# A change to a kernel

A Trainium2 kernel in raw Bass. Each change is traced through the code before it is run; then its result is given, and at the end why.

## The inputs

From the reference program:

~~~python
kernel_name = 'mk_decoder_preln_d1_seqx_r4_ae3bd0'
~~~

The reference program's inputs, by name, type and shape:

~~~text
x: float32 [8, 256, 256]
ctx_1024: float32 [8, 77, 256]
mask_BxSxS2_bk1: bool [8, 256, 77]
L0_attn_W_q: float32 [256, 256]
L0_attn_W_k: float32 [256, 256]
L0_attn_W_v: float32 [256, 256]
L0_attn_W_o: float32 [256, 256]
L0_xattn_W_Q: float32 [256, 1024]
L0_xattn_W_K: float32 [256, 1024]
L0_xattn_W_V: float32 [256, 1024]
L0_xattn_W_O: float32 [1024, 256]
L0_ffn_W_fc: float32 [1024, 256]
L0_ffn_b_fc: float32 [1024]
L0_ffn_A_fc: float32 [16, 256]
L0_ffn_B_fc: float32 [1024, 16]
L0_ffn_W_proj: float32 [256, 1024]
L0_ffn_b_proj: float32 [256]
L0_ffn_A_proj: float32 [16, 1024]
L0_ffn_B_proj: float32 [256, 16]
~~~

## The kernel

This version passes the check below. Parts that the changes do not touch are left out, as marked.

~~~python
from contextlib import ExitStack
import numpy as np
import concourse.bass as bass
from concourse import mybir
P = 128
F32 = mybir.dt.float32
F32R = mybir.dt.float32r
BF16 = mybir.dt.bfloat16
U8 = mybir.dt.uint8
ALU = mybir.AluOpType
ACT = mybir.ActivationFunctionType
AX_X = mybir.AxisListType.X
RMAX = bass.bass_isa.ReduceOp.max
EPS = 1e-5
QMAX = 127.0
ROUND = 12582912.0
NEG = -float(2.0 ** 100)
LORA_SCALE = 2.0
def decoder_layer(nc, x, ctxT, mask, wqT, wkT, wvT, woT, wQ, wK, wV, wO, wfcT, bfc, Afc, BfcT,
                  wpjT, bpj, Apj, BpjT, cos, sin, out):
    NB, T, D = x.shape
    QT = T // P
    KD = D // P
    H = 16
    DH = D // H
    HH = H // 2
    HI = DH // 2
    S2 = mask.shape[2]
    XD = wQ.shape[1]
    XM = XD // P
    DX = XD // H
    R = Afc.shape[0]
    F = wfcT.shape[1]
    FM = F // P
    PAIR = 2 * S2
    W = 256
    STK = 3 * DH
    SX = STK + 2
    SCALE = float(DH) ** -0.5
    XSCALE = float(DX) ** -0.5
    with ExitStack() as ctx:
        def sb(name, shape, dt=F32):
            return ctx.enter_context(nc.sbuf_tensor(name, shape, dt))
        def sem(name):
            return ctx.enter_context(nc.semaphore(name))
        bank = ctx.enter_context(nc.psum_tensor("banks", [P, 8, 512], F32))
        def halves(b, w=W):
            return bank[:, b, :].rearrange("p (a n) -> p a n", n=w)
# ... lines 49 to 92 left out
        xbT = pair("xbT", [P, KD, T])
        q2 = pair("q2", [P, XM, T])
        hid = q2
        KW = (XM - 1) * PAIR + W
# ... lines 97 to 105 left out
        LOAD = KD * XD
# ... lines 107 to 109 left out
        gl = work[:, 0:o].rearrange("p (r a t) -> p r a t", r=2, t=T)
# ... lines 111 to 115 left out
        NS = NB * S2
        HS = NS // 2
        VT = -(-NS // P)
        LOAD = KD * XD
# ... lines 120 to 126 left out
        k2_dram = nc.dram_tensor("k2_dram", [2, P, XM, NS], F32, kind="Internal").ap()
        v2_dram = nc.dram_tensor("v2_dram", [NS, XD], F32, kind="Internal").ap()
# ... lines 129 to 149 left out
        o_ps, x1_ok = sem("o_ps"), sem("x1_ok")
        lnb_st, lnb_mv, lnb_rs, xn_b_ok = sem("lnb_st"), sem("lnb_mv"), sem("lnb_rs"), sem("xn_b_ok")
        xbT_ps, xbT_hi, xbT_lo = sem("xbT_ps"), sem("xbT_hi"), sem("xbT_lo")
# ... lines 153 to 158 left out
        fc_ps, gl_ok, hid_hi, hid_lo = sem("fc_ps"), sem("gl_ok"), sem("hid_hi"), sem("hid_lo")
        y_ps, y_ok, y_st = sem("y_ps"), sem("y_ok"), sem("y_st")
        def elements(first, step):
            def run(eng):
                first()
                step(0, None, 1)
                step(1, 0, 2)
                with eng.Fori(2, NB - 1) as i:
                    step(i, i - 1, i + 1)
                step(NB - 1, NB - 2, None)
                step(None, NB - 1, None)
            return run
        N_CONST = 5
# ... lines 172 to 179 left out
        RAW_DMAS = [3, 1, 1, 1, 1, 1, 1, 1, 1]
# ... lines 181 to 192 left out
        def _(sp):
# ... lines 194 to 218 left out
            def first():
                stacks(0)
            def step(a, b, n):
# ... lines 222 to 243 left out
                if a is not None:
                    sp.wait_ge(x1_ok, a)
                    sp.sem_inc(waited_sp, 1)
                    sp.dma_start(x_res[:], x[a].rearrange("(q p) d -> p q d", p=P)).then_inc(xres_ld, 16)
# ... lines 248 to 257 left out
        def _(pool):
# ... lines 259 to 313 left out
            def rotate(a, w):
                pool.wait_ge(trig, 2 * a + w + 1)
                if w == 0:
                    pool.wait_ge(ut_ps, a)
                pool.tensor_tensor(rot[:, w, 0, :], tcos[:, 0, :], tsin[:, 1, :], ALU.subtract)
                pool.tensor_tensor(rot[:, w, 1, :], tcos[:, 1, :], tsin[:, 0, :], ALU.add).then_inc(rot_ok, 1)
                pool.wait_ge(rot_hi, 2 * a + w + 1)
                pool.wait_ge(rot_ok, 2 * a + w + 1)
                pool.tensor_tensor(rot_s[1][:, w], rot[:, w], rot_s[0][:, w].bitcast(F32),
                                   ALU.subtract).then_inc(rot_lo, 1)
            def inverse_deviation(rs, ve_ok, rs_ok, n):
                pool.wait_ge(ve_ok, n + 1)
                pool.tensor_tensor(rs[:], rs[:], half_a[:], ALU.pow).then_inc(rs_ok, 1)
# ... lines 327 to 331 left out
            def residual_bias(b):
                pool.wait_ge(x2_ok, b + 1)
                pool.wait_ge(y_ok, b)
                for q in range(QT):
                    last = pool.tensor_tensor(x2b[:, q, :], x2[:, q, :], bpj_t[:], ALU.add)
                last.then_inc(x2b_ok, 1)
            def hidden_lo(b, g):
                pool.wait_ge(hid_hi, 4 * b + g + 1)
                pool.tensor_tensor(hid[1][:, 2 * g:2 * g + 2], gl[:, g % 2],
                                   hid[0][:, 2 * g:2 * g + 2].bitcast(F32), ALU.subtract).then_inc(hid_lo, 1)
            def first():
                inverse_deviation(rs_a, lna_ve, lna_rs, 0)
                rotate(0, 0)
                rotate(0, 1)
                start_b()
            def step(a, b, n):
                A, B, N = a is not None, b is not None, n is not None
# ... lines 349 to 354 left out
                    inverse_deviation(rs_b, lnb_ve, lnb_rs, 2 * b + 1)
                    residual_bias(b)
                if N:
                    rotate(n, 0)
                if A and not B:
                    quantisers()
                if B:
                    hidden_lo(b, 0)
                    hidden_lo(b, 1)
                if A:
                    inverse_deviation(rs_b, lnb_ve, lnb_rs, 2 * a)
                if N:
                    rotate(n, 1)
                if B:
                    hidden_lo(b, 2)
                    hidden_lo(b, 3)
                    pool.wait_ge(y_ok, b + 1)
                    pool.dma_start(out[b].rearrange("(q p) d -> p q d", p=P), y).then_inc(y_st, 16)
            elements(first, step)(pool)
            pool.wait_ge(y_st, 16 * NB)
        @block.tensor
        def _(pe):
# ... lines 377 to 382 left out
            def keys(m):
                if m == 0:
                    pe.wait_ge(w_lo, CTX_W + 1)
                for half in range(2):
                    n = 2 * m + half
                    if n >= 4:
                        pe.wait_ge(kx_lo, n - 3)
                    for k in range(KD):
                        mm = product(bank[:, 3 + n % 4, 0:HS], both(kv_w, slice(None), k, slice(m * P, m * P + P)),
                                     both(ctx_s, slice(None), k, slice(half * HS, (half + 1) * HS)),
                                     k == 0, k == KD - 1)
                    mm.then_inc(kx_ps, 1)
            def values2(t):
                if t == 0:
                    pe.wait_ge(w_lo, WV_W + 1)
                    pe.wait_ge(kx_lo, 2 * XM)
                rows = min(P, NS - t * P)
                for half in range(2):
                    n = 2 * t + half
                    if n >= 4:
                        pe.wait_ge(vx_ok, n - 3)
                    for k in range(KD):
                        mm = product(bank[0:rows, 3 + n % 4, :], both(ctx_s, slice(None), k, slice(t * P, t * P + rows)),
                                     both(kv_w, slice(None), k, slice(half * 512, (half + 1) * 512)),
                                     k == 0, k == KD - 1)
                    mm.then_inc(vx_ps, 1)
# ... lines 409 to 416 left out
            def lora_down():
                pe.wait_ge(lora_ld, 16 * 4)
                pe.wait_ge(wstep, 6)
                for m in range(FM):
                    mm = pe.matmul(bank[:, 3 + m // 2, (m % 2) * D:(m % 2 + 1) * D], v2[0:R, m * P:(m + 1) * P],
                                   x2[0:R, 1, :], start=True, stop=True)
                mm.then_inc(lora_ps, 1)
            def transpose_a(a):
                pe.wait_ge(xn_a_ok, a + 1)
                for k in range(KD):
                    for q in range(QT):
                        mm = pe.transpose(bank[:, 2, k * T + q * P:k * T + (q + 1) * P],
                                          xn_a[:, q, k * P:(k + 1) * P], ident[:])
                mm.then_inc(xaT_ps, 1)
            def project(a, w):
                if w == 0:
                    pe.wait_ge(xaT_hi, a + 1)
                    pe.wait_ge(xaT_lo, a + 1)
                    pe.wait_ge(u_ok, 2 * a)
                for j in range(2):
                    for k in range(KD):
                        mm = product(halves(2 - w)[:, j, :],
                                     both(wqkv, slice(None), k, slice(w * D + j * P, w * D + (j + 1) * P)),
                                     both(xaT, slice(None), k), k == 0, k == KD - 1)
                mm.then_inc(qk_ps, 1)
            def project_v(a):
                pe.wait_ge(trig, 2 * a + 1)
                for q in range(QT):
                    for k in range(KD):
                        mm = product(halves(2)[:, q, :], both(xaT, slice(None), k, slice(q * P, (q + 1) * P)),
                                     both(wqkv, slice(None), k, slice(2 * D, 3 * D)), k == 0, k == KD - 1)
                mm.then_inc(v_ps, 1)
            def scores(a, h):
                bk = h % 3
                if h == 0:
                    pe.wait_ge(stack_ld, 16 * 24 * (a + 1))
                    pe.wait_ge(x1_ok, a)
                elif h == 1:
                    pe.wait_ge(trig, 2 * a + 2)
                elif h == 2:
                    pe.wait_ge(v_ok, a + 1)
                else:
                    pe.wait_ge(s_max, H * a + h - 2)
                pe.matmul(bank[:, bk, P:3 * P], ident_bf[:], causal_qk[:].rearrange("p a n -> p (a n)"),
                          start=True, stop=False, skip_group_check=True)
                rows = slice(64 * (h % 2), 64 * (h % 2) + STK)
                for q in (1, 0):
                    mm = pe.matmul(halves(bk)[:, 1 - q, :], q_stack[rows, h // 2, q * P:(q + 1) * P],
                                   k_stack[rows, h // 2, :], start=False, stop=(q == 0), skip_group_check=True)
                mm.then_inc(s_ps, 1)
            def transpose_max(a):
                pe.wait_ge(m_split, 2 * a + 2)
                for q in range(QT):
                    mm = pe.transpose(bank[0:32, 0, q * P:(q + 1) * P],
                                      mneg_s[:, q].rearrange("p a c h -> p (a c h)").bitcast(F32), ident[:])
                mm.then_inc(mT_ps, 1)
            def shifted(a, n):
                g, p = n // 2, n % 2
                if n == 0:
                    pe.wait_ge(shift_ld, 16 * 2 * (a + 1))
                if n >= 2:
                    pe.wait_ge(p_ok, H * a + n - 1)
                bk = n % 2
                pe.matmul(bank[:, bk, P:3 * P], ident_bf[:], causal_kq[:].rearrange("p a n -> p (a n)"),
                          start=True, stop=False, skip_group_check=True)
                rows = slice(64 * p, 64 * p + SX)
                for k in (1, 0):
                    mm = pe.matmul(halves(bk)[:, 1 - k, :], k_stack[rows, g, k * P:(k + 1) * P],
                                   q_stack[rows, g, :], start=False, stop=(k == 0), skip_group_check=True)
                mm.then_inc(st_ps, 1)
            def weigh(a, g):
                pe.wait_ge(p_ok, H * a + 4 * g + 4)
                if g == 0:
                    pe.wait_ge(v_ok, a + 1)
                if g == 2:
                    pe.wait_ge(u_ok, 2 * a + 1)
                dst = halves(2)[:, g % 2, :]
                for j in range(4):
                    pe.matmul(dst[32 * j:32 * j + 32, :], v_aug[:, 0, 4 * g + j, :],
                              probs[:, (4 * g + j) % 8, P:3 * P], start=True, stop=False, skip_group_check=True)
                for j in range(4):
                    mm = pe.matmul(dst[32 * j:32 * j + 32, P:T], v_aug[:, 1, 4 * g + j, :],
                                   probs[:, (4 * g + j) % 8, 0:P], start=False, stop=True, skip_group_check=True)
                mm.then_inc(pv_ps, 1)
            def turn_a(a):
                pe.wait_ge(u_ok, 2 * a + 2)
                for q in range(QT):
                    for g in range(4):
                        mm = pe.transpose(bank[:, q, g * P:(g + 1) * P], unnorm[:, g, q * P:(q + 1) * P], ident[:])
                mm.then_inc(ut_ps, 1)
            def turn_back_a(a):
                pe.wait_ge(att_ok, a + 1)
                for k in range(KD):
                    for q in range(QT):
                        mm = pe.transpose(bank[:, 1, k * T + q * P:k * T + (q + 1) * P],
                                          attn[:, q, k * P:(k + 1) * P], ident[:])
                mm.then_inc(atT_ps, 1)
            def output_a(a):
                pe.wait_ge(att_hi, a + 1)
                pe.wait_ge(att_lo, a + 1)
                for q in range(QT):
                    for k in range(KD):
                        mm = product(halves(0)[:, q, :], both(attn_s, slice(None), k, slice(q * P, (q + 1) * P)),
                                     both(wo, slice(None), k), k == 0, k == KD - 1)
                mm.then_inc(o_ps, 1)
            def transpose_b(b, n):
                pe.wait_ge(xn_b_ok, 2 * b + n + 1)
                if n == 0:
                    pe.wait_ge(y_ok, b)
                for k in range(KD):
                    for q in range(QT):
                        mm = pe.transpose(bank[:, 7, k * T + q * P:k * T + (q + 1) * P],
                                          xn_b[:, q, k * P:(k + 1) * P], ident[:])
                mm.then_inc(xbT_ps, 1)
            def queries(b, g):
                if g == 0:
                    pe.wait_ge(xbT_hi, 2 * b + 1)
                    pe.wait_ge(xbT_lo, 2 * b + 1)
                    pe.wait_ge(gl_ok, 4 * b)
                for c in range(2):
                    m = 2 * g + c
                    for k in range(KD):
                        mm = product(halves(3 + g)[:, c, :], both(wq2, slice(None), k, slice(m * P, (m + 1) * P)),
                                     both(xbT, slice(None), k), k == 0, k == KD - 1)
                mm.then_inc(q2_ps, 1)
            def scores2(b, g):
                if g == 0:
                    pe.wait_ge(q2_lo, 4 * b + 2)
                    pe.wait_ge(mask_ok, b + 1)
                    pe.wait_ge(k2_ld, 16 * 4 * (b + 1))
                else:
                    pe.wait_ge(q2_lo, 4 * b + 4)
                    pe.wait_ge(sub_ok, 4 * b + g)
                for c in range(2):
                    m = 2 * g + c
                    dst = halves(3 + c)
                    for q in range(QT):
                        pe.matmul(dst[:, q, 0:PAIR], ident_bf[:], mask_bf[:, q].rearrange("p a s -> p (a s)"),
                                  start=(q == 0), stop=False, skip_group_check=True)
                    for q in range(QT):
                        mm = product(dst[:, q, :], both(q2, slice(None), m, slice(q * P, (q + 1) * P)),
                                     both(k2, slice(None), slice(m * PAIR, m * PAIR + W)), False, q == QT - 1,
                                     skip_group_check=True)
                mm.then_inc(s2_ps, 1)
            def transpose2(b, g):
                pe.wait_ge(nrm_ok, 4 * b + g + 1)
                if g >= 1:
                    pe.wait_ge(c2_lo, 4 * b + g)
                for c in range(2):
                    for p in range(2):
                        for q in range(QT):
                            mm = pe.transpose(bank[0:S2, 5 + c, p * T + q * P:p * T + (q + 1) * P],
                                              sc2[g % 2][:, c * QT + q, p, :], ident[:])
                mm.then_inc(t2_ps, 1)
            def weigh2(b, g):
                pe.wait_ge(p2T_ok, 4 * b + g + 1)
                if g == 0:
                    pe.wait_ge(v2_ld, 16 * (b + 1))
                for c in range(2):
                    for j in range(4):
                        col = (2 * g + c) * P + 32 * j
                        mm = pe.matmul(halves(5)[32 * j:32 * j + 32, c, :], v2[:, col:col + 32],
                                       p2T[:, 2 * c + j // 2, :], start=True, stop=True, skip_group_check=True)
                mm.then_inc(c2_ps, 1)
            def output2(b, g):
                pe.wait_ge(c2_hi, 4 * b + g + 1)
                pe.wait_ge(c2_lo, 4 * b + g + 1)
                for c in range(2):
                    m = 2 * g + c
                    for q in range(QT):
                        mm = product(halves(7)[:, q, :], both(c2, slice(None), c, slice(q * P, (q + 1) * P)),
                                     both(wo2, slice(None), m), m == 0 and q == 0, m == XM - 1,
                                     skip_group_check=True)
                mm.then_inc(o2_ps, 1)
            def hidden(b, g):
                if g == 0:
                    pe.wait_ge(xbT_hi, 2 * b + 2)
                    pe.wait_ge(xbT_lo, 2 * b + 2)
                    pe.wait_ge(c2_lo, 4 * b + 4)
                for c in range(2):
                    m = 2 * g + c
                    for k in range(KD):
                        mm = product(halves(3 + g)[:, c, :], both(wfc, slice(None), k, slice(m * P, (m + 1) * P)),
                                     both(xbT, slice(None), k), k == 0, k == KD - 1)
                mm.then_inc(fc_ps, 1)
            def project_down(b, g):
                pe.wait_ge(hid_lo, 4 * b + g + 1)
                for c in range(2):
                    m = 2 * g + c
                    for q in range(QT):
                        mm = product(halves(7)[:, q, :], both(hid, slice(None), m, slice(q * P, (q + 1) * P)),
                                     both(wpj, slice(None), m), m == 0 and q == 0, m == FM - 1,
                                     skip_group_check=True)
                if g == 3:
                    mm.then_inc(y_ps, 1)
# ... lines 612 to 618 left out
            def step(a, b, n):
                A, B, N = a is not None, b is not None, n is not None
                if B:
                    for g in range(4):
                        queries(b, g)
                    scores2(b, 0)
                    scores2(b, 1)
                if A and not B:
                    for m in range(XM):
                        keys(m)
                if A:
                    scores(a, 0)
                    scores(a, 1)
                    scores(a, 2)
                if B:
                    transpose2(b, 0)
                if A:
                    scores(a, 3)
                    scores(a, 4)
                if B:
                    weigh2(b, 0)
                    scores2(b, 2)
                if A:
                    scores(a, 5)
                    scores(a, 6)
                if B:
                    transpose2(b, 1)
                if A:
                    scores(a, 7)
                if B:
                    output2(b, 0)
                    weigh2(b, 1)
                    scores2(b, 3)
                if A:
                    scores(a, 8)
                    scores(a, 9)
                if B:
                    transpose2(b, 2)
                    output2(b, 1)
                if A:
                    scores(a, 10)
                    scores(a, 11)
                if B:
                    weigh2(b, 2)
                if A:
                    scores(a, 12)
                    scores(a, 13)
                if B:
                    transpose2(b, 3)
                    output2(b, 2)
                if A:
                    scores(a, 14)
                    scores(a, 15)
                if B:
                    weigh2(b, 3)
                if A:
                    transpose_max(a)
                if B:
                    output2(b, 3)
                if A and not B:
                    for t in range(VT):
                        values2(t)
                if N:
                    transpose_a(n)
                if A:
# ... lines 684 to 690 left out
                if B:
                    transpose_b(b, 1)
                if A:
                    for h in range(8, 12):
                        shifted(a, h)
                    weigh(a, 1)
                if B:
                    hidden(b, 0)
                if A:
                    shifted(a, 12)
                    shifted(a, 13)
                if B:
                    hidden(b, 1)
                if A:
                    shifted(a, 14)
                    shifted(a, 15)
                    weigh(a, 2)
                    weigh(a, 3)
                if B:
                    hidden(b, 2)
                if N:
                    project(n, 0)
                if A:
                    turn_a(a)
                if B:
                    hidden(b, 3)
                if A:
                    turn_back_a(a)
                if A and not B:
                    lora_up()
                    lora_down()
                if B:
                    project_down(b, 0)
                if A:
                    output_a(a)
                if N:
                    project(n, 1)
                if B:
                    project_down(b, 1)
                if N:
                    project_v(n)
                if B:
                    project_down(b, 2)
                    project_down(b, 3)
                if A:
                    if not B:
                        pe.wait_ge(w_lo, PJ_W + 1)
                    transpose_b(a, 0)
            elements(first, step)(pe)
        @block.scalar
        def _(act):
            def split_hi(k):
                act.wait_ge(raw_sem[k], raw_count[k])
                if k == WV_W:
                    act.wait_ge(kx_ps, 2 * XM)
# ... lines 746 to 750 left out
            def keys(m):
                if m == 0:
                    split_hi(WK_W)
                    split_hi(CTX_W)
                for n in (2 * m, 2 * m + 1):
                    act.wait_ge(kx_ps, n + 1)
                    if n >= 2:
                        act.wait_ge(kx_st[n % 2], 32 * (n // 2))
                    act.activation(k_out[n % 2][0], bank[:, 3 + n % 4, 0:HS], ACT.Copy).then_inc(kx_hi, 1)
            def values2():
                split_hi(WV_W)
                for n in range(2 * VT):
                    act.wait_ge(vx_ps, n + 1)
                    if n >= 2:
                        act.wait_ge(vx_st[n % 2], 16 * (n // 2))
                    rows = min(P, NS - n // 2 * P)
                    act.activation(v2w[0:rows, (n % 2) * 512:(n % 2 + 1) * 512], bank[0:rows, 3 + n % 4, :],
                                   ACT.Copy).then_inc(vx_ok, 1)
                split_hi(WQ_W)
                split_hi(WO2_W)
            def copy(dst, src, done):
                act.activation(dst, src, ACT.Copy).then_inc(done, 1)
            def xaT_part(a):
                act.wait_ge(xaT_ps, a + 1)
                act.wait_ge(v_ps, a)
                copy(xaT[0][:].rearrange("p k t -> p (k t)"), bank[:, 2, :], xaT_hi)
            def values(a):
                act.wait_ge(v_ps, a + 1)
                act.wait_ge(pv_ps, 4 * a)
                copy(v_aug[:, :, :, 0:DH], halves(2).rearrange("p q (h d) -> p q h d", h=H), v_ok)
            def rotated(a, w):
                act.wait_ge(rot_ok, 2 * a + w + 1)
                if w == 1:
                    act.wait_ge(o_ps, a)
                copy(rot_s[0][:, w], rot[:, w], rot_hi)
            def maxima(a):
                act.wait_ge(mT_ps, a + 1)
                act.wait_ge(shift_ld, 32 * a)
                copy(mnegT[:], bank[0:32, 0, 0:T], mT_ok)
            def exponentials(a, n):
                act.wait_ge(st_ps, H * a + n + 1)
# ... lines 792 to 795 left out
                else:
                    act.wait_ge(pv_ps, 4 * a + n // 4 - 1)
                act.activation(probs[:, n % 8, :], bank[:, n % 2, P:4 * P], ACT.Exp, scale=SCALE).then_inc(p_ok, 1)
            def unnormalised(a, c):
                act.wait_ge(pv_ps, 4 * a + 2 * c + 2)
                if c == 0:
                    act.wait_ge(rot_lo, 2 * a + 2)
                copy(unnorm[:, 2 * c:2 * c + 2], halves(2), u_ok)
            def attention_hi(a):
                act.wait_ge(atT_ps, a + 1)
                act.wait_ge(stack_ld, 16 * 24 * (a + 1))
                copy(attn_s[0].rearrange("p k t -> p (k t)"), bank[:, 1, :], att_hi)
            def xbT_part(b, n):
                act.wait_ge(xbT_ps, 2 * b + n + 1)
                act.wait_ge(fc_ps if n == 0 else q2_ps, 4 * b + 4 * n)
                copy(xbT[0][:].rearrange("p k t -> p (k t)"), bank[:, 7, :], xbT_hi)
            def queries(b, g):
                act.wait_ge(q2_ps, 4 * b + g + 1)
                if g == 0:
                    act.wait_ge(y_ps, b)
                copy(q2[0][:, 2 * g:2 * g + 2], halves(3 + g), q2_hi)
            def exponentials2(b, g):
                act.wait_ge(sub_ok, 4 * b + g + 1)
                act.activation(sc2[g % 2], sc2[g % 2], ACT.Exp, scale=XSCALE).then_inc(e2_ok, 1)
            def probabilities2(b, g):
                act.wait_ge(t2_ps, 4 * b + g + 1)
                if g == 0:
                    act.wait_ge(hid_lo, 4 * b)
                else:
                    act.wait_ge(c2_ps, 4 * b + g)
                copy(p2T.rearrange("p (c a) t -> p c (a t)", c=2), bank[0:S2, 5:7, :], p2T_ok)
            def context_hi(b, g):
                act.wait_ge(c2_ps, 4 * b + g + 1)
                act.wait_ge(o2_ps, 4 * b + g)
                copy(c2[0][:], halves(5), c2_hi)
            def hidden(b, g):
                act.wait_ge(fc_ps, 4 * b + g + 1)
                if g == 0:
                    act.wait_ge(c2_ps, 4 * b + 4)
                    act.wait_ge(s2_ps, 4 * b + 4)
                if g >= 2:
                    act.wait_ge(hid_lo, 4 * b + g - 1)
                for c in range(2):
                    m = 2 * g + c
                    last = act.activation(gl[:, g % 2, c, :], halves(3 + g)[:, c, :], ACT.Gelu,
                                          bias=bfc_t[:, m:m + 1])
                last.then_inc(gl_ok, 1)
                act.wait_ge(gl_ok, 4 * b + g + 1)
                copy(hid[0][:, 2 * g:2 * g + 2], gl[:, g % 2], hid_hi)
            def first():
                xaT_part(0)
# ... lines 847 to 852 left out
            def step(a, b, n):
                A, B, N = a is not None, b is not None, n is not None
                if B:
# ... lines 856 to 859 left out
                    probabilities2(b, 0)
                    context_hi(b, 0)
                    exponentials2(b, 2)
                    probabilities2(b, 1)
                    context_hi(b, 1)
                    exponentials2(b, 3)
                    probabilities2(b, 2)
                    context_hi(b, 2)
                    probabilities2(b, 3)
                if A and not B:
                    for m in range(XM):
                        keys(m)
                if A:
                    maxima(a)
                if B:
                    context_hi(b, 3)
                if A and not B:
                    values2()
                if N:
                    xaT_part(n)
                if A:
                    for h in range(6):
# ... lines 882 to 887 left out
                    unnormalised(a, 0)
                    for h in range(12, 16):
                        exponentials(a, h)
                    unnormalised(a, 1)
                if B:
                    hidden(b, 0)
                if N:
                    rotated(n, 0)
                if A:
                    attention_hi(a)
                if A and not B:
                    split_hi(FC_W)
                    split_hi(PJ_W)
                if B:
                    hidden(b, 1)
                    hidden(b, 2)
                    hidden(b, 3)
                if N:
                    rotated(n, 1)
# ... lines 907 to 911 left out
        def _(dve):
            def split_lo(k):
                dve.wait_ge(w_hi, k + 1)
                dve.tensor_tensor(split_to[k][1], raw_of[k], split_to[k][0].bitcast(F32),
                                  ALU.subtract).then_inc(w_lo, 1)
            def quantise(n, k):
                w = raw_of[k]
                dve.wait_ge(raw_sem[k], raw_count[k])
                dve.tensor_reduce(wmax[:, 0:1], w, AX_X, ALU.max, apply_absolute_value=True).then_inc(wmax_ok, 1)
                dve.wait_ge(wmax_all, n + 1)
                dve.tensor_scalar(wscale[:, n:n + 1], wmax[:, 1:2], 1.0 / QMAX, None, ALU.mult).then_inc(wstep, 1)
                dve.wait_ge(wstep, 6 * n + 1)
                dve.reciprocal(winv[:, n:n + 1], wscale[:, n:n + 1]).then_inc(wstep, 1)
                dve.wait_ge(wstep, 6 * n + 2)
                dve.tensor_scalar(w, w, winv[:, n:n + 1], ROUND, ALU.mult, ALU.add).then_inc(wstep, 1)
                dve.wait_ge(wstep, 6 * n + 3)
                dve.tensor_scalar(w, w, ROUND, QMAX, ALU.subtract, ALU.min).then_inc(wstep, 1)
                dve.wait_ge(wstep, 6 * n + 4)
                dve.tensor_scalar(w, w, -QMAX - 1.0, wscale[:, n:n + 1], ALU.max, ALU.mult).then_inc(wstep, 1)
                dve.wait_ge(wstep, 6 * n + 5)
                dve.wait_ge(lora_ps, n + 1)
                dve.scalar_tensor_tensor(out=w, in0=bank[:, 3:7, :].rearrange("p b n -> p (b n)"), scalar=LORA_SCALE,
                                         in1=w, op0=ALU.mult, op1=ALU.add).then_inc(wstep, 1)
            def keys(m):
                if m == 0:
                    split_lo(WK_W)
                    split_lo(CTX_W)
                for n in (2 * m, 2 * m + 1):
                    dve.wait_ge(kx_hi, n + 1)
                    dve.tensor_tensor(k_out[n % 2][1], bank[:, 3 + n % 4, 0:HS], k_out[n % 2][0].bitcast(F32),
                                      ALU.subtract).then_inc(kx_lo, 1)
            def statistics(src, st, mv, rs, sems, ve_ok, n):
                st_ok, mv_ok, rs_ok, xn_ok = sems
# ... lines 945 to 954 left out
            def norm(src, xn, mv, rs, sems, n):
# ... lines 956 to 960 left out
                last.then_inc(xn_ok, 1)
            def low(dst, src, hi, done):
                dve.tensor_tensor(dst, src, hi.bitcast(F32), ALU.subtract).then_inc(done, 1)
            sems_a = (lna_st, lna_mv, lna_rs, xn_a_ok)
            sems_b = (lnb_st, lnb_mv, lnb_rs, xn_b_ok)
            def statistics_a(a):
                dve.wait_ge(x_ld, 16 * (a + 1))
                statistics(x_in, st_a, mv_a, rs_a, sems_a, lna_ve, a)
            def norm_a(a):
                dve.wait_ge(xaT_ps, a)
                norm(x_in, xn_a, mv_a, rs_a, sems_a, a)
            def xaT_part(a):
                dve.wait_ge(xaT_hi, a + 1)
                low(xaT[1][:].rearrange("p k t -> p (k t)"), bank[:, 2, :],
                    xaT[0][:].rearrange("p k t -> p (k t)"), xaT_lo)
            def rotary(a, w):
                dve.wait_ge(qk_ps, 2 * a + w + 1)
                if w == 0:
                    dve.wait_ge(pv_ps, 4 * a)
                    dve.wait_ge(const_ld, 16 * 4)
                else:
                    dve.wait_ge(rot_ok, 2 * a + w)
                for dst, table in ((tcos, cos_t), (tsin, sin_t)):
                    last = dve.tensor_tensor(dst, halves(2 - w),
                                             table[:].rearrange("p t -> p () t").broadcast_to([P, 2, T]), ALU.mult)
                last.then_inc(trig, 1)
            def maxima(a, h):
                dve.wait_ge(s_ps, H * a + h + 1)
                if h == 0:
                    dve.wait_ge(m_split, 2 * a)
                for q in range(QT):
                    off = (1 - q) * W
                    last = dve.tensor_reduce(mneg[:, q, h % 2, h // 2:h // 2 + 1], bank[:, h % 3, off:off + (q + 1) * P],
                                             AX_X, ALU.max, negate=True)
                last.then_inc(s_max, 1)
            def split_max(a):
                dve.wait_ge(s_max, H * a + H)
                dve.wait_ge(mT_ps, a)
                dve.tensor_copy(mneg_s[:, :, :, 0, :], mneg[:]).then_inc(m_split, 1)
                dve.wait_ge(m_split, 2 * a + 1)
                low(mneg_s[:, :, :, 1, :], mneg[:], mneg_s[:, :, :, 0, :], m_split)
            def attention(a):
                dve.wait_ge(ut_ps, a + 1)
                u = bank[:, 0:QT, :].rearrange("p q (h e) -> p q h e", h=H)
                dve.reciprocal(rc_a[:], u[:, :, :, DH]).then_inc(rca_ok, 1)
                dve.wait_ge(rca_ok, a + 1)
                for q in range(QT):
                    last = dve.tensor_tensor(attn[:, q, :].rearrange("p (h d) -> p h d", h=H), u[:, q, :, 0:DH],
                                             rc_a[:, q].rearrange("p h -> p h ()").broadcast_to([P, H, DH]), ALU.mult)
                last.then_inc(att_ok, 1)
            def attention_lo(a):
                dve.wait_ge(att_hi, a + 1)
                low(attn_s[1].rearrange("p k t -> p (k t)"), bank[:, 1, :],
                    attn_s[0].rearrange("p k t -> p (k t)"), att_lo)
            def residual_a(a):
                dve.wait_ge(o_ps, a + 1)
                dve.wait_ge(xres_ld, 16 * (a + 1))
                dve.wait_ge(x2_ok, a)
                dve.tensor_tensor(x1[:], halves(0), x_res[:], ALU.add).then_inc(x1_ok, 1)
            def mask_bias(b):
                dve.wait_ge(mask_ld, 16 * (b + 1))
# ... lines 1022 to 1025 left out
                last.then_inc(mask_ok, 1)
            def statistics_b(b, n):
                dve.wait_ge(x1_ok if n == 0 else x2_ok, b + 1)
                statistics(x1 if n == 0 else x2, st_b, mv_b, rs_b, sems_b, lnb_ve, 2 * b + n)
            def norm_b(b, n):
                dve.wait_ge(xbT_ps, 2 * b + n)
                norm(x1 if n == 0 else x2, xn_b, mv_b, rs_b, sems_b, 2 * b + n)
            def xbT_part(b, n):
                dve.wait_ge(xbT_hi, 2 * b + n + 1)
                low(xbT[1][:].rearrange("p k t -> p (k t)"), bank[:, 7, :],
                    xbT[0][:].rearrange("p k t -> p (k t)"), xbT_lo)
            def queries(b, g):
                dve.wait_ge(q2_hi, 4 * b + g + 1)
                low(q2[1][:, 2 * g:2 * g + 2], halves(3 + g), q2[0][:, 2 * g:2 * g + 2], q2_lo)
            def softmax2(b, g):
                r = g % 2
                dve.wait_ge(s2_ps, 4 * b + g + 1)
                ps = bank[:, 3:5, :].rearrange("p c (q n) -> p (c q) n", q=2)[:, :, 0:PAIR] \
                    .rearrange("p g (a s) -> p g a s", a=2)
                dve.tensor_reduce(mx2[:, r], ps, AX_X, ALU.max).then_inc(mx2_ok, 1)
                dve.wait_ge(mx2_ok, 4 * b + g + 1)
                if g < 2:
                    dve.wait_ge(t2_ps, 4 * b)
                else:
                    dve.wait_ge(t2_ps, 4 * b + g - 1)
                dve.tensor_tensor(sc2[r], ps, mx2[:, r].rearrange("p g a -> p g a ()").broadcast_to([P, 4, 2, S2]),
                                  ALU.subtract).then_inc(sub_ok, 1)
            def sums2(b, g):
                r = g % 2
                dve.wait_ge(e2_ok, 4 * b + g + 1)
                dve.tensor_reduce(sm2[:, r], sc2[r], AX_X, ALU.add).then_inc(sm2_ok, 1)
                dve.wait_ge(sm2_ok, 4 * b + g + 1)
                dve.reciprocal(rc2[:, r], sm2[:, r]).then_inc(rc2_ok, 1)
            def context_lo(b, g):
                dve.wait_ge(c2_hi, 4 * b + g + 1)
                low(c2[1][:], halves(5), c2[0][:], c2_lo)
            def residual_b(b):
                dve.wait_ge(o2_ps, 4 * b + 4)
                dve.wait_ge(x2b_ok, b)
                dve.tensor_tensor(x2[:], halves(7), x1[:], ALU.add).then_inc(x2_ok, 1)
            def result(b):
                dve.wait_ge(y_ps, b + 1)
                dve.wait_ge(x2b_ok, b + 1)
                dve.wait_ge(y_st, 16 * b)
                dve.tensor_tensor(y, halves(7), x2b, ALU.add).then_inc(y_ok, 1)
            def first():
                statistics_a(0)
                norm_a(0)
                xaT_part(0)
                split_lo(QKV_W)
                rotary(0, 0)
                rotary(0, 1)
                split_lo(WO_W)
            def step(a, b, n):
                A, B, N = a is not None, b is not None, n is not None
                if B:
                    mask_bias(b)
                    for g in range(4):
                        queries(b, g)
                    softmax2(b, 0)
                    sums2(b, 0)
                    softmax2(b, 1)
                if A and not B:
                    for m in range(XM):
                        keys(m)
                if A:
                    maxima(a, 0)
                    maxima(a, 1)
                if B:
                    sums2(b, 1)
                if A:
                    maxima(a, 2)
                    maxima(a, 3)
                    maxima(a, 4)
                if B:
                    context_lo(b, 0)
                    softmax2(b, 2)
                if A:
                    maxima(a, 5)
                    maxima(a, 6)
                if B:
                    sums2(b, 2)
                if A:
                    maxima(a, 7)
                if B:
                    context_lo(b, 1)
                    softmax2(b, 3)
                if A:
                    maxima(a, 8)
                    maxima(a, 9)
                if B:
                    sums2(b, 3)
                if N:
                    statistics_a(n)
                if A:
                    maxima(a, 10)
                    maxima(a, 11)
                if B:
                    context_lo(b, 2)
                if A:
                    for h in range(12, 16):
                        maxima(a, h)
                    split_max(a)
                if A and not B:
                    split_lo(WV_W)
                    split_lo(WQ_W)
                    split_lo(WO2_W)
                if N:
                    norm_a(n)
                if B:
                    context_lo(b, 3)
                if N:
                    xaT_part(n)
                if B:
                    residual_b(b)
                    statistics_b(b, 1)
                    norm_b(b, 1)
                    xbT_part(b, 1)
                if N:
                    rotary(n, 0)
                if A:
                    attention(a)
                    attention_lo(a)
                if A and not B:
                    quantise(0, FC_W)
                    split_lo(FC_W)
                    quantise(1, PJ_W)
                    split_lo(PJ_W)
                if A:
                    residual_a(a)
                    statistics_b(a, 0)
                if N:
                    rotary(n, 1)
                if A:
                    norm_b(a, 0)
                if B:
                    result(b)
                if A:
                    xbT_part(a, 0)
            elements(first, step)(dve)
IN_ORDER = ["x", "ctxT", "mask", "wqT", "wkT", "wvT", "woT", "wQ", "wK", "wV", "wO", "wfcT", "bfc", "Afc", "BfcT",
            "wpjT", "bpj", "Apj", "BpjT", "cos", "sin"]
def rotary_tables(tokens, head_width, repeat):
    half = head_width // 2
    theta = np.float32(10000.0) ** (np.float32(-2.0) * np.arange(half, dtype=np.float32) / np.float32(head_width))
    angles = np.arange(tokens, dtype=np.float32)[None, :] * theta.astype(np.float32)[:, None]
    rows = [np.tile(np.repeat(f(angles).astype(np.float32), repeat, axis=0), (2, 1)) for f in (np.cos, np.sin)]
    return rows
def kernel(x, ctx_1024, mask_BxSxS2_bk1, L0_attn_W_q, L0_attn_W_k, L0_attn_W_v, L0_attn_W_o, L0_xattn_W_Q,
# ... lines 1175 to 1178 left out
    H = 16
# ... lines 1180 to 1199 left out
    for name in IN_ORDER:
        a = np.ascontiguousarray(laid[name])
        arrays[f"in_{name}"] = a
        args.append(nc.dram_tensor(f"in_{name}", a.shape, mybir.dt.from_np(a.dtype), kind="ExternalInput").ap())
    out = nc.dram_tensor("out_y", x.shape, F32, kind="ExternalOutput").ap()
# ... lines 1205 to 1208 left out
~~~

## The check

Each version is built for the chip and then run in the instruction-level simulator with its race detector on. The run must end, and the outputs must be finite and agree with the reference within bounds. A version can fail by a data race, a semaphore race, a deadlock, NaN or inf, wrong values, a read of memory that it has not written, or a refusal by the build. The simulator fills memory that was never written with NaN and refuses most reads of bytes that still belong to an earlier tile.

## Change 1, to the kernel above

~~~diff
--- before.py
+++ after.py
@@ -335,10 +335,6 @@
                 for q in range(QT):
                     last = pool.tensor_tensor(x2b[:, q, :], x2[:, q, :], bpj_t[:], ALU.add)
                 last.then_inc(x2b_ok, 1)
-            def hidden_lo(b, g):
-                pool.wait_ge(hid_hi, 4 * b + g + 1)
-                pool.tensor_tensor(hid[1][:, 2 * g:2 * g + 2], gl[:, g % 2],
-                                   hid[0][:, 2 * g:2 * g + 2].bitcast(F32), ALU.subtract).then_inc(hid_lo, 1)
             def first():
                 inverse_deviation(rs_a, lna_ve, lna_rs, 0)
                 rotate(0, 0)
@@ -358,16 +354,11 @@
                     rotate(n, 0)
                 if A and not B:
                     quantisers()
-                if B:
-                    hidden_lo(b, 0)
-                    hidden_lo(b, 1)
                 if A:
                     inverse_deviation(rs_b, lnb_ve, lnb_rs, 2 * a)
                 if N:
                     rotate(n, 1)
                 if B:
-                    hidden_lo(b, 2)
-                    hidden_lo(b, 3)
                     pool.wait_ge(y_ok, b + 1)
                     pool.dma_start(out[b].rearrange("(q p) d -> p q d", p=P), y).then_inc(y_st, 16)
             elements(first, step)(pool)
@@ -450,7 +441,8 @@
                 bk = h % 3
                 if h == 0:
                     pe.wait_ge(stack_ld, 16 * 24 * (a + 1))
-                    pe.wait_ge(x1_ok, a)
+                    if not (isinstance(a, int) and a == 0):
+                        pe.wait_ge(xbT_lo, 2 * a - 1)
                 elif h == 1:
                     pe.wait_ge(trig, 2 * a + 2)
                 elif h == 2:
@@ -521,11 +513,9 @@
                 mm.then_inc(o_ps, 1)
             def transpose_b(b, n):
                 pe.wait_ge(xn_b_ok, 2 * b + n + 1)
-                if n == 0:
-                    pe.wait_ge(y_ok, b)
                 for k in range(KD):
                     for q in range(QT):
-                        mm = pe.transpose(bank[:, 7, k * T + q * P:k * T + (q + 1) * P],
+                        mm = pe.transpose(bank[:, 7 * n, k * T + q * P:k * T + (q + 1) * P],
                                           xn_b[:, q, k * P:(k + 1) * P], ident[:])
                 mm.then_inc(xbT_ps, 1)
             def queries(b, g):
@@ -579,6 +569,8 @@
                                        p2T[:, 2 * c + j // 2, :], start=True, stop=True, skip_group_check=True)
                 mm.then_inc(c2_ps, 1)
             def output2(b, g):
+                if g == 0:
+                    pe.wait_ge(y_ok, b)
                 pe.wait_ge(c2_hi, 4 * b + g + 1)
                 pe.wait_ge(c2_lo, 4 * b + g + 1)
                 for c in range(2):
@@ -622,7 +614,6 @@
                     for g in range(4):
                         queries(b, g)
                     scores2(b, 0)
-                    scores2(b, 1)
                 if A and not B:
                     for m in range(XM):
                         keys(m)
@@ -631,9 +622,12 @@
                     scores(a, 1)
                     scores(a, 2)
                 if B:
+                    scores2(b, 1)
+                if A:
+                    scores(a, 3)
+                if B:
                     transpose2(b, 0)
                 if A:
-                    scores(a, 3)
                     scores(a, 4)
                 if B:
                     weigh2(b, 0)
@@ -643,10 +637,10 @@
                     scores(a, 6)
                 if B:
                     transpose2(b, 1)
+                    output2(b, 0)
                 if A:
                     scores(a, 7)
                 if B:
-                    output2(b, 0)
                     weigh2(b, 1)
                     scores2(b, 3)
                 if A:
@@ -662,19 +656,20 @@
                     weigh2(b, 2)
                 if A:
                     scores(a, 12)
-                    scores(a, 13)
                 if B:
                     transpose2(b, 3)
                     output2(b, 2)
                 if A:
+                    scores(a, 13)
+                if B:
+                    weigh2(b, 3)
+                if A:
                     scores(a, 14)
                     scores(a, 15)
                 if B:
-                    weigh2(b, 3)
+                    output2(b, 3)
                 if A:
                     transpose_max(a)
-                if B:
-                    output2(b, 3)
                 if A and not B:
                     for t in range(VT):
                         values2(t)
@@ -694,48 +689,46 @@
                     for h in range(8, 12):
                         shifted(a, h)
                     weigh(a, 1)
-                if B:
-                    hidden(b, 0)
-                if A:
                     shifted(a, 12)
                     shifted(a, 13)
                 if B:
-                    hidden(b, 1)
+                    hidden(b, 0)
                 if A:
                     shifted(a, 14)
                     shifted(a, 15)
                     weigh(a, 2)
                     weigh(a, 3)
                 if B:
+                    hidden(b, 1)
+                if A:
+                    turn_a(a)
+                if B:
                     hidden(b, 2)
                 if N:
                     project(n, 0)
                 if A:
-                    turn_a(a)
+                    turn_back_a(a)
                 if B:
                     hidden(b, 3)
-                if A:
-                    turn_back_a(a)
                 if A and not B:
                     lora_up()
                     lora_down()
+                if A:
+                    output_a(a)
+                if N:
+                    project(n, 1)
                 if B:
                     project_down(b, 0)
-                if A:
-                    output_a(a)
-                if N:
-                    project(n, 1)
-                if B:
                     project_down(b, 1)
                 if N:
                     project_v(n)
-                if B:
-                    project_down(b, 2)
-                    project_down(b, 3)
                 if A:
                     if not B:
                         pe.wait_ge(w_lo, PJ_W + 1)
                     transpose_b(a, 0)
+                if B:
+                    project_down(b, 2)
+                    project_down(b, 3)
             elements(first, step)(pe)
         @block.scalar
         def _(act):
@@ -808,7 +801,7 @@
             def xbT_part(b, n):
                 act.wait_ge(xbT_ps, 2 * b + n + 1)
                 act.wait_ge(fc_ps if n == 0 else q2_ps, 4 * b + 4 * n)
-                copy(xbT[0][:].rearrange("p k t -> p (k t)"), bank[:, 7, :], xbT_hi)
+                copy(xbT[0][:].rearrange("p k t -> p (k t)"), bank[:, 7 * n, :], xbT_hi)
             def queries(b, g):
                 act.wait_ge(q2_ps, 4 * b + g + 1)
                 if g == 0:
@@ -1032,7 +1025,7 @@
                 norm(x1 if n == 0 else x2, xn_b, mv_b, rs_b, sems_b, 2 * b + n)
             def xbT_part(b, n):
                 dve.wait_ge(xbT_hi, 2 * b + n + 1)
-                low(xbT[1][:].rearrange("p k t -> p (k t)"), bank[:, 7, :],
+                low(xbT[1][:].rearrange("p k t -> p (k t)"), bank[:, 7 * n, :],
                     xbT[0][:].rearrange("p k t -> p (k t)"), xbT_lo)
             def queries(b, g):
                 dve.wait_ge(q2_hi, 4 * b + g + 1)
@@ -1063,6 +1056,9 @@
                 dve.wait_ge(o2_ps, 4 * b + 4)
                 dve.wait_ge(x2b_ok, b)
                 dve.tensor_tensor(x2[:], halves(7), x1[:], ALU.add).then_inc(x2_ok, 1)
+            def hidden_lo(b, g):
+                dve.wait_ge(hid_hi, 4 * b + g + 1)
+                low(hid[1][:, 2 * g:2 * g + 2], gl[:, g % 2], hid[0][:, 2 * g:2 * g + 2], hid_lo)
             def result(b):
                 dve.wait_ge(y_ps, b + 1)
                 dve.wait_ge(x2b_ok, b + 1)
@@ -1083,18 +1079,20 @@
                     for g in range(4):
                         queries(b, g)
                     softmax2(b, 0)
-                    sums2(b, 0)
-                    softmax2(b, 1)
                 if A and not B:
                     for m in range(XM):
                         keys(m)
                 if A:
                     maxima(a, 0)
+                if B:
+                    sums2(b, 0)
+                    softmax2(b, 1)
+                if A:
                     maxima(a, 1)
+                    maxima(a, 2)
                 if B:
                     sums2(b, 1)
                 if A:
-                    maxima(a, 2)
                     maxima(a, 3)
                     maxima(a, 4)
                 if B:
@@ -1115,53 +1113,67 @@
                     maxima(a, 9)
                 if B:
                     sums2(b, 3)
-                if N:
-                    statistics_a(n)
                 if A:
                     maxima(a, 10)
                     maxima(a, 11)
                 if B:
                     context_lo(b, 2)
                 if A:
-                    for h in range(12, 16):
-                        maxima(a, h)
+                    maxima(a, 12)
+                    maxima(a, 13)
+                if B:
+                    context_lo(b, 3)
+                if A:
+                    maxima(a, 14)
+                    maxima(a, 15)
                     split_max(a)
+                if B:
+                    residual_b(b)
+                if N:
+                    statistics_a(n)
                 if A and not B:
                     split_lo(WV_W)
                     split_lo(WQ_W)
                     split_lo(WO2_W)
+                if B:
+                    statistics_b(b, 1)
                 if N:
                     norm_a(n)
                 if B:
-                    context_lo(b, 3)
+                    norm_b(b, 1)
                 if N:
                     xaT_part(n)
                 if B:
-                    residual_b(b)
-                    statistics_b(b, 1)
-                    norm_b(b, 1)
                     xbT_part(b, 1)
+                if A:
+                    attention(a)
                 if N:
                     rotary(n, 0)
                 if A:
-                    attention(a)
                     attention_lo(a)
                 if A and not B:
                     quantise(0, FC_W)
                     split_lo(FC_W)
                     quantise(1, PJ_W)
                     split_lo(PJ_W)
+                if B:
+                    hidden_lo(b, 0)
                 if A:
                     residual_a(a)
                     statistics_b(a, 0)
                 if N:
                     rotary(n, 1)
+                if B:
+                    hidden_lo(b, 1)
                 if A:
                     norm_b(a, 0)
                 if B:
+                    hidden_lo(b, 2)
+                    hidden_lo(b, 3)
+                if A:
+                    xbT_part(a, 0)
+                if B:
                     result(b)
-                if A:
-                    xbT_part(a, 0)
             elements(first, step)(dve)
 IN_ORDER = ["x", "ctxT", "mask", "wqT", "wkT", "wvT", "woT", "wQ", "wK", "wV", "wO", "wfcT", "bfc", "Afc", "BfcT",
             "wpjT", "bpj", "Apj", "BpjT", "cos", "sin"]
~~~

### Trace

1. Hunks in order:
 - Pool: `hidden_lo` and its four calls go; it waited on `hid_hi`, incremented `hid_lo`, and touched `gl`, `hid`.
 - PE `scores(a, 0)`: the wait `x1_ok >= a` becomes `xbT_lo >= 2a-1`, skipped for the Python int 0; bank 0.
 - PE `transpose_b`: target `bank[:, 7 * n]`, so n=0 uses bank 0 and n=1 bank 7; the wait `y_ok >= b` goes.
 - PE `output2(b, 0)`: gains `y_ok >= b`; bank 7.
 - PE `step`: scores2, transpose2, output2, weigh2, hidden, turn_a, project_down and transpose_b calls are reordered.
 - ACT `xbT_part`: reads bank 7*n. No ACT order change.
 - DVE `xbT_part`: reads bank 7*n. `hidden_lo` is added.
 - DVE `step`: softmax2(1), sums2, context_lo(3), residual_b, statistics, norm_b(b, 1), attention, hidden_lo and result move. `context_lo(b, 3)` now precedes `split_max(a)`.

2. Is bank 0 free when `transpose_b(a, 0)` writes it? `output_a` fills bank 0; DVE `residual_a` reads it after `o_ps` and writes `x1`. `statistics_b(a, 0)` waits on `x1_ok >= a+1`, `norm_b(a, 0)` comes later, and its `last.then_inc(xn_ok, 1)` on `xn_b_ok` is what `pe.wait_ge(xn_b_ok, 2 * b + n + 1)` takes. The semaphore chain puts the read of bank 0 before the write. Between them, PE `project(n, 1)` uses bank 1 and `project_v` bank 2. No overlap.

3. Does the next element respect that bank-0 data? `xbT_lo` goes to 1 from (0,0), 2 from (0,1), 3 from (1,0), 4 from (1,1), 5 from (2,0). For a=1 the wait is 1, for a=2 it is 3, and for a=NB-1 it is 2NB-3: each is the count after `xbT_part(a-1, 0)`. DVE's low half follows `xbT_hi`, so ACT's read of bank 0 is finished too. For a=0, bank 0 has no earlier transpose_b. Closed by `pe.wait_ge(xbT_lo, 2 * a - 1)`.

4. Is bank 7 safe without the old `y_ok` wait? In step(1,0,2), `output2(0, 0)` starts the o2 group in bank 7 with y_ok >= 0. For b=1 it waits on y_ok >= 1, and `result(0)` reads the bank before that increment. `transpose_b(b, 1)` overwrites bank 7 after `xn_b_ok >= 2b+2`, and `norm_b(b, 1)` follows `residual_b(b)` through `x2_ok`. `project_down(b, 0)` waits on hid_lo, which follows hidden, which PE gated on `xbT_lo >= 2b+2`. The bank's users stay ordered.

5. `hidden_lo` on DVE: both inputs and the output are the same views as before, SBUF fp32 and F32R, and `low` is the same subtract. It waits on `hid_hi >= 4b+g+1`, reads `gl[:, g % 2]` and `hid[0]`, both from ACT, and increments `hid_lo`. ACT reuses `gl[0]` at g=2 only after `hid_lo >= 4b+1`. The q2 alias was last read by scores2(b, 3), and ACT hidden(b, 0) waits on `s2_ps >= 4b+4` ahead of hid_hi. The waits that left Pool (`hid_hi`) guarded only that instruction among printed lines; the left-out placements of x2b and y inside memory are not guessed at.

6. The start of step(1,0,2) on PE and DVE, a=1, b=0. DVE: mask_bias, queries, softmax2(0,0) with s2_ps >= 1, maxima(1,0), sums2(0,0), softmax2(0,1) with s2_ps >= 2. PE: queries, scores2(0,0), scores 0, 1, 2, then scores2(0,1) with sub_ok >= 1. scores(1,2) needs v_ok >= 2 and no DVE work that stands behind softmax2(0,1); scores(1,3) needs s_max >= 17, given by maxima(1,0). This part runs on.

7. Middle of the same step. PE transpose2(0,0), weigh2(0,0), scores2(0,2), transpose2(0,1), output2(0,0), and so on. DVE context_lo(0,0) needs c2_hi >= 1; ACT context_hi(0,0) stands right after probabilities2(0,0) and needs c2_ps >= 1, given by weigh2(0,0), which PE issues after scores(1,4). scores(1,4) needs s_max >= 18, given by maxima(1,1), ahead of context_lo(0,0). The same check for g=1 and g=2 closes: context_hi(b, 1) and (b, 2) are ahead of `maxima(a)` on ACT.

8. Now g=3. DVE order after the change: maxima 12, 13, `context_lo(b, 3)`, maxima 14, 15, `split_max(a)`. `context_lo` begins with `dve.wait_ge(c2_hi, 4 * b + g + 1)`: c2_hi >= 4 for b=0. Who makes the fourth increment? ACT's step prints `probabilities2(b, 3)`, then `if A: maxima(a)`, and only then `if B: context_hi(b, 3)`. The diff leaves that order. ACT `maxima(1)` begins with `act.wait_ge(mT_ps, a + 1)`: mT_ps >= 2.

9. Who raises mT_ps to 2? PE `transpose_max(1)`, which begins `pe.wait_ge(m_split, 2 * a + 2)`: m_split >= 4. Step 0 left m_split at 2. The other two increments are both in DVE `split_max(1)`, which stands behind `context_lo(0, 3)` in the DVE's own stream. So DVE waits on ACT, ACT waits on PE, and PE waits on DVE. PE also meets the cycle earlier: `output2(0, 3)` now precedes `transpose_max(1)` and waits on c2_hi >= 4 as well.

10. Can another line break it? The left-out ACT lines before `probabilities2(b, 0)` could hold a fourth context_hi only with c2_ps >= 4, which needs p2T_ok >= 4 from later ACT work; that would block too. The three earlier context_hi calls give 3 and no more, with step 0 giving none since B is false there. In the old order split_max(a) came before context_lo(b, 3), and transpose_max before output2(b, 3), so the ring was open. The Trainium skill page "ScalarE: Activation LUTs" does not offer reordering, and the TensorE page says ACT and DVE are strict FIFO; TensorE only pulls weight loads ahead, so nothing passes the blocked waits.

11. Remaining places, briefly. In the tail, `hidden_lo(b, 0)` needs ACT hidden(b, 0), which follows unnormalised(a, 1) and precedes attention_hi; DVE has `attention_lo(a)` before it, and PE issues hidden(b, 0) before turn_a, so it closes. `transpose_b(a, 0)` before `project_down(b, 2)` needs norm_b(a, 0), which needs only hidden_lo(b, 1) ahead of it; ACT hidden(b, 1) has PE's hidden(b, 1) well before. No cycle there.

12. Weighing. Bank moves and count changes close. The ring of step 9 holds on every schedule, first in step(1,0,2), and it needs no unseen line. No race was found in step 0 or the part of step 1 that runs before it. The forecast is that DVE, ACT and PE stop for ever at c2_hi, mT_ps and c2_hi/m_split.

Verdict before the run: it deadlocks (chance of passing: 3 in 100).

### Result

The version deadlocked.

~~~text
DeadlockException: Deadlock detected!
simulate(): machine quiescent with 12 timeline(s) still parked — deadlock:
  Core 0: ACT waits for PE, PE waits for ACT.
  The program has branches, so an instruction said to be still to come may never run.
  Core 0: ACT is stuck at I-3550 (EventSemaphore, just before kernel.py:765): mT_ps (Sem146) is 1 and must be >= 2. PE I-1422 (Matmult, kernel.py:462) would add 1, but comes 14 instructions after I-1407, where PE is stuck; 2 more instructions would add to it.
  Core 0: PE is stuck at I-1407 (EventSemaphore, just before kernel.py:369): c2_hi (Sem186) is 3 and must be >= 4. ACT I-3554 (Activation, kernel.py:765) would add 1, but comes 3 instructions after I-3550, where ACT is stuck; 12 more instructions would add to it.
  Core 0: SP is stuck at I-153 (DMACopy, kernel.py:252): mT_ok (Sem147) is 1 and must be >= 2. ACT I-3551 (Activation, kernel.py:765) would add 1,
~~~

## Trying a fix

Steps 8 and 9 found it. ACT's mT_ps, 1 of 2, is `maxima(1)` ahead of `context_hi(0, 3)`; PE's c2_hi, 3 of 4, is the moved `output2(0, 3)` ahead of `transpose_max(1)`. ACT must issue the context copy first, matching both new orders.

~~~diff
--- before.py
+++ after.py
@@ -860,4 +860,5 @@
                     context_hi(b, 2)
                     probabilities2(b, 3)
+                    context_hi(b, 3)
                 if A and not B:
                     for m in range(XM):
@@ -865,6 +866,4 @@
                 if A:
                     maxima(a)
-                if B:
-                    context_hi(b, 3)
                 if A and not B:
                     values2()
~~~

`context_hi(b, 3)` needs c2_ps from `weigh2(b, 3)` and o2_ps from `output2(b, 2)`, both ahead of `output2(b, 3)` on PE and free of `maxima(a)`. DVE then passes `context_lo(b, 3)` and reaches `split_max(a)`. No count or buffer changes. The risk is a second fault in the reordered tail, which no run has reached with B true; its printed waits close, but memory aliases left out remain uncertain. Chance of passing: 87 in 100.

The patched version passed the check.

The run confirms that moving `context_hi(b, 3)` ahead of `maxima(a)` opens the rings, and that the tail which the forecast feared passes the check; the patched version was not run on a chip. This is a cure: no wait, count or buffer changes, and every reordering of the change stays. It gives up only ACT's freedom to copy the maxima before the last context copy. The forecast's remark on aliases rested on left-out lines.

## Why change 1 failed

The rule comes from the code: on an in-order engine a wait must be met by work that is not queued behind it, either directly or through the waits of other engines. The same ACT order stood in the original kernel, where `transpose_max(a)` came before `output2(b, 3)` and `split_max(a)` before `context_lo(b, 3)`. The Trainium skill page "Debugging Trainium Hangs" names unsatisfiable semaphore waits as a cause of hangs. A chip would hang too; not run.

The trace in hindsight. The trace's forecast was right. Steps 8 and 9 decided it, and step 9 also named the ring of PE and ACT that the message reports.

Step 11 is false where it says that `norm_b(a, 0)` "needs only hidden_lo(b, 1) ahead of it": DVE also has `hidden_lo(b, 0)`, `residual_a(a)`, `statistics_b(a, 0)` and `rotary(n, 1)` ahead of it in that part of the step. Its finding of no cycle in the tail holds all the same: the patched version passed with the tail's order unchanged on DVE, PE and ACT.

Step 12 leaves PE's stop at "c2_hi/m_split"; the message settles it as `c2_hi`. Step 10 weighed left-out ACT lines; the count in the message shows that they held no fourth `context_hi`.

To carry over. When calls are reordered on an in-order engine, list each wait that moved and each wait whose increment moved or now stands behind a moved wait. For each, name the engine that meets it and what stands ahead of that increment in its own stream, and follow those waits in turn until they end or return to the start. Here the unchanged ACT order of `maxima(a)` before `context_hi(b, 3)` closed the ring.
